# A change to a kernel

A Trainium2 kernel in raw Bass. Each change is traced through the code before it is run; then its result is given, and at the end why.

## The inputs

From the reference program:

~~~python
kernel_name = 'mk_gps_d1_gnn_r16_032e58'
~~~

The reference program's inputs, by name, type and shape:

~~~text
x: float32 [3125, 256]
src: int32 [103125]
dst: int32 [103125]
edge_type_8: int32 [103125]
L0_gnn_weights: float32 [3, 8, 256, 256]
L0_gnn_roots: float32 [3, 256, 256]
L0_gnn_biases: float32 [3, 256]
L0_mix_W_qkv: float32 [256, 384]
L0_mix_W_out: float32 [128, 256]
L0_mix_b_out: float32 [256]
L0_ffn_Wr: float32 [256, 8]
L0_ffn_br: float32 [8]
L0_ffn_ln_g: float32 [8, 256]
L0_ffn_ln_b: float32 [8, 256]
L0_ffn_W1: float32 [8, 256, 1024]
L0_ffn_b1: float32 [8, 1024]
L0_ffn_W2: float32 [8, 1024, 256]
L0_ffn_b2: float32 [8, 256]
~~~

## The kernel

This version passes the check below. Parts that the changes do not touch are left out, as marked.

~~~python
import concourse.bass as bass
from concourse import mybir
from contextlib import ExitStack
F32 = mybir.dt.float32
I32 = mybir.dt.int32
U32 = mybir.dt.uint32
ALU = mybir.AluOpType
ACT = mybir.ActivationFunctionType
AXX = mybir.AxisListType.X
P = 128
N_NODES, D = 3125, 256
KD = D // P
NT = -(-N_NODES // P)
NP = NT * P
LAST = N_NODES - (NT - 1) * P
TG = 5
NG = NT // TG
REL, LAYERS = 8, 3
EDGES = 103125
WIN = 64
GWIN = 400
# ... lines 22 to 31 left out
NO_NODE = 8192.0
HEADS, DH = 4, 32
HID = HEADS * DH
NCH = 8
# ... lines 36 to 45 stand in the diff
    with ctx:
        ctx.enter_context(nc.allow_non_contiguous_dma(reason="short bias and window columns"))
# ... lines 48 to 53 stand in the diff
        ident = sb("ident", [P, P])
        ones = sb("ones", [P, P])
        zcol = sb("zcol", [P, 1])
        iota_w = sb("iota_w", [P, GWIN])
        stats = sb("stats", [P, NT, 6])
        mv = sb("mv", [P, NT, 2])
# ... lines 60 to 65 stand in the diff
        def carve(n):
            a = arena[:, used[0]:used[0] + n]
            used[0] += n
            assert used[0] <= ARENA, used[0]
            return a
        idx_i = carve(EC * P).bitcast(I32)
# ... lines 72 to 99 left out
        used[0] = mark
# ... lines 101 to 103 left out
        ktok = carve(2 * P).rearrange("p (c n) -> p c n", c=2)
        nkmax = carve(1)
        ksum = carve(1)
        krec = carve(1)
# ... lines 108 to 136 stand in the diff
            var_made sd_made rstd_made xn_made xn_turned stage_full
# ... lines 138 to 150 stand in the diff
                return
            eng.wait_ge(S[s] if isinstance(s, str) else s, v)
        def wait_apart(eng, s, v):
            wait(eng, s, v)
            eng.nop(nofuse=True)
        def steps(eng, n, body):
            body(0)
            with eng.Fori(1, n) as i:
                body(i)
        def tile_of(a, t):
            return a[:, bass.ds(t, 1), :].rearrange("p o n -> p (o n)")
# ... lines 162 to 164 left out
        def _(sp):
            sp.dma_start(xtok[:, 0:NT - 1, :], x[0:(NT - 1) * P, :].rearrange("(t p) d -> p t d", p=P)).then_inc(S["x_in"], 16)
            sp.wait_ge(S["pads"], 1)
            sp.dma_start(xtok[0:LAST, NT - 1, :], x[(NT - 1) * P:N_NODES, :]).then_inc(S["x_in"], 16)
            def layer_weights(l):
                for k in range(KD):
# ... lines 171 to 176 stand in the diff
                sp.dma_start(e[:, 0:FULL_C, :], a[0:at0].rearrange("(c p l) -> p c l", p=P, l=P)).then_inc(S["edge_in"], 16)
                sp.dma_start(e[0:FULL_R, FULL_C, :], a[at0:at1].rearrange("(p l) -> p l", l=P)).then_inc(S["edge_in"], 16)
                sp.dma_start(e[FULL_R:FULL_R + 1, FULL_C, 0:REST], a[at1:EDGES].rearrange("(p l) -> p l", p=1)).then_inc(S["edge_in"], 16)
            sp.dma_start(wqkv_sb, wqkv.rearrange("(k p) n -> p k n", p=P)).then_inc(S["mixw_in"], 16)
            sp.dma_start(wout_sb, wout).then_inc(S["mixw_in"], 16)
            sp.dma_start(bout_sb[0:1, :], bout.rearrange("(o n) -> o n", o=1)).then_inc(S["mixw_in"], 16)
            for l in range(LAYERS):
                sp.dma_start(bias_g[:, l, :], gbias[l].rearrange("(k p) -> p k", p=P)).then_inc(S["gb_in"], 16)
            sp.wait_ge(S["edges_made"], 1)
            sp.dma_start(win_dram.rearrange("(c p) -> p c", p=P), e_wini).then_inc(S["win_out"], 16)
            sp.wait_ge(S["win_out"], 16)
            sp.dma_start(win_row[0:1, :], win_dram.rearrange("(o n) -> o n", o=1)).then_inc(S["win_in"], 16)
            for l in range(LAYERS):
                yd = y_dram[l % 2].rearrange("(t p r) d -> p t (r d)", p=P, r=REL)
                def store(t):
                    for c in range(4):
                        wait(sp, "y_act" if c % 2 == 0 else "y_dve", 2 * NT * l + 2 * t + c // 2 + 1)
                        sp.dma_start(yd[:, bass.ds(t, 1), c * 512:(c + 1) * 512].rearrange("p o n -> p (o n)"),
                                     ybuf[:, c, :]).then_inc(s_yst[c], 16)
                steps(sp, NT, store)
                if l + 1 < LAYERS:
                    sp.wait_ge(S["node_mm"], NT * (l + 1))
# ... lines 199 to 221 stand in the diff
            nc.gpsimd.memset(e_src, 0).then_inc(S["pads"], 1)
            nc.gpsimd.memset(e_typ, 0).then_inc(S["pads"], 1)
            nc.gpsimd.memset(e_dst, int(NO_NODE)).then_inc(S["pads"], 1)
# ... lines 225 to 232 stand in the diff
                for c in range(4):
                    pool.wait_ge(s_yst[c], 16 * NT * (l + 1))
                yd = y_dram[l % 2]
                def gather(i):
                    for h in range(2):
                        wait(pool, "ix_ready", 2 * STEPS * l + 2 * i + h + 1)
                        pool.nop(nofuse=True)
                        for j in range(h * HALF, h * HALF + HALF):
                            nc.gpsimd.indirect_dma_start(
# ... lines 242 to 247 stand in the diff
            nc.scalar.activation(rstd[:, :], mv[:, :, 1], ACT.Sqrt).then_inc(S["sd_made"], 1)
            for b, (o, n0, n1) in enumerate(((idx_i, 0, 4), (idx_i, 4, EC), (dloc, 0, 4), (dloc, 4, EC), (dabs, 0, 4), (dabs, 4, EC))):
                act.wait_ge(S["edge_turned"], b + 1)
                nc.scalar.copy(o[:, n0 * P:n1 * P], bank[b][:, 0:(n1 - n0) * P]).then_inc(S["edge_back"], 1)
            act.wait_ge(S["gb_in"], 16 * LAYERS)
            for l in range(LAYERS):
                if l > 0:
                    act.wait_ge(S["layer_done"], l)
                def node_out(i):
                    if l > 0:
                        for j in range(TG):
                            t = TG * i + j
                            wait_apart(act, "node_mm", NT * l + t + 1 - TG)
                            nc.scalar.activation(stage[:, j, :, :], hT_all[:, :, bass.ds(TOK * i + P * j, P)],
                                                 ACT.Relu).then_inc(S["stage_full"], 1)
                    else:
                        for j in range(TG):
                            t = TG * i + j
                            wait(act, "xn_turned", t + 1)
                            wait(act, "node_mm", t + 1 - TG)
                            nc.scalar.copy(stage[:, j, :, :], bank[6 + j % 2][:, 0:D].rearrange("p (k n) -> p k n", k=KD)).then_inc(S["stage_full"], 1)
# ... lines 269 to 279 left out
                if l == 0:
                    act.wait_ge(S["kmax_made"], 1)
                    nc.scalar.activation(kT[:, 0:N_NODES], kT[:, 0:N_NODES], ACT.Exp, bias=nkmax, accum_out=ksum).then_inc(S["kexp_made"], 1)
                def ring(i):
                    for h in range(2):
                        wait(act, "tile_mm", ETILES * l + STEP * i + HALF * (h - 1))
                        nc.scalar.copy(idx_ring[:, h * HALF:(h + 1) * HALF],
                                       idx_i[:, bass.ds(STEP * i + h * HALF, HALF)]).then_inc(S["ix_ready"], 1)
                steps(act, STEPS, ring)
            act.wait_ge(S["layer_done"], LAYERS)
            def sigmoid(i):
                for j in range(TG):
                    wait_apart(act, "sg_turned", TG * i + j + 1 - TG)
                    nc.scalar.activation(yT[:, j, :, :], hT_all[:, :, bass.ds(TOK * i + P * j, P)], ACT.Sigmoid).then_inc(S["sg_made"], 1)
# ... lines 294 to 296 left out
            act.wait_ge(S["sg_turned"], NT)
            def y_back(i):
                for j in range(TG):
                    t = TG * i + j
                    wait(act, "y_turned", t + 1)
                    wait(act, "router_mm", t + 1 - TG)
                    nc.scalar.copy(yT[:, j, :, :], bank[j % 2][:, 0:D].rearrange("p (k n) -> p k n", k=KD)).then_inc(S["y_out"], 1)
# ... lines 304 to 328 stand in the diff
            def link(ins):
                chain[0] += 1
                ins.then_inc(S["chain_v"], 1)
                dve.wait_ge(S["chain_v"], chain[0])
            def fence():
                link(nc.vector.memset(zcol[:, :], 0.0))
            def row_stats(rows):
                with dve.Fori(0, NT) as t:
                    nc.vector.bn_stats(tile_of(stats, t), tile_of(rows, t))
                fence()
                for t in range(NT):
# ... lines 340 to 346 stand in the diff
            link(nc.vector.tensor_copy(e_dstf, e_dst))
            nc.vector.scalar_tensor_tensor(out=e_idx, in0=e_src, scalar=float(REL), in1=e_typ, op0=ALU.mult, op1=ALU.add)
            link(nc.vector.tensor_reduce(out=e_win, in_=e_dstf, op=ALU.min, axis=AXX))
            link(nc.vector.tensor_scalar(e_win, e_win, float(NP - WIN), None, ALU.min))
            nc.vector.tensor_copy(e_wini, e_win).then_inc(S["edges_made"], 1)
            link(nc.vector.tensor_tensor(e_loc, e_dstf, e_win.unsqueeze(2).to_broadcast([P, EC, P]), ALU.subtract))
# ... lines 353 to 355 left out
            nc.vector.tensor_reduce(out=e_viol, in_=e_in.rearrange("p c n -> p (c n)"), op=ALU.add, axis=AXX).then_inc(S["edges_made"], 1)
# ... lines 357 to 360 left out
            for l in range(LAYERS):
                def node_out(i):
                    if l == 0:
                        for j in range(TG):
                            t = TG * i + j
                            wait(dve, "xn_turned", t + 1 - TG)
                            nc.vector.tensor_scalar(xnt[:, j, :], tile_of(xtok, t), mv[:, bass.ds(t, 1), 0],
                                                    rstd[:, bass.ds(t, 1)], ALU.subtract, ALU.mult).then_inc(S["xn_made"], 1)
# ... lines 369 to 380 left out
                if l == 0:
# ... lines 382 to 391 left out
                    for h in range(HEADS):
                        r = slice(h * DH, (h + 1) * DH)
                        last = nc.vector.tensor_copy(ctxT[r, r], bank[2][r, r])
# ... lines 395 to 404 left out
                with dve.If(outside < 1):
# ... lines 406 to 413 left out
                    def adds(i):
                        _, wins = nc.values_load_multi_w_load_instructions(
                            win_row[0:1, bass.ds(STEP * i, STEP)], engines=(dve.engine,), min_val=0, max_val=NP - WIN,
                            skip_runtime_bounds_check_because="clamped when they were made")
                        for h in range(2):
                            for j in range(h * HALF, h * HALF + HALF):
# ... lines 420 to 423 left out
                                nc.vector.tensor_tensor(a, a, bank[j % 2][:, 0:KD * WIN].rearrange("p (k n) -> p k n", k=KD),
                                                        ALU.add).then_inc(S["tile_add"], 1)
# ... lines 426 to 428 left out
                with dve.Else():
                    with dve.Fori(0, ETILES) as n:
                        nc.vector.tensor_copy(gcol[:, 0:1], dabs[:, bass.ds(n, 1)]).then_inc(S["gen_hot"], 1)
                        with dve.Fori(0, NGW) as v:
                            g = (n + ETILES * l) * NGW + v
                            dve.wait_ge(S["gen_hot"], (n + ETILES * l) * (2 * NGW + 1) + v * 2 + 1)
                            nc.vector.tensor_scalar(ghot, iota_w[:, :], gcol[:, 0:1], None, ALU.is_equal).then_inc(S["gen_hot"], 1)
                            dve.wait_ge(S["gen_hot"], (n + ETILES * l) * (2 * NGW + 1) + v * 2 + 2)
                            nc.vector.tensor_scalar(gcol[:, 0:1], gcol[:, 0:1], float(-GWIN), None, ALU.add).then_inc(S["gen_hot"], 1)
                            dve.wait_ge(S["gen_mm"], g + 1)
                            for k in range(KD):
                                a = hT_all[:, k, bass.ds(v * GWIN, GWIN)]
# ... lines 441 to 446 stand in the diff
                    wait(dve, "sg_turned", t + 1)
                    nc.vector.tensor_tensor(tile_of(xtok, t), tile_of(xtok, t), bank[j % 2][:, 0:D], ALU.add).then_inc(S["sg_add"], 1)
            steps(dve, NG, gnn_add)
            dve.wait_ge(S["sg_add"], NT)
            row_stats(xtok)
            dve.wait_ge(S["sd_made"], 2)
            link(nc.vector.reciprocal(rstd[:, :], rstd[:, :]))
            def normed(i, j, s, slot_free):
                t = TG * i + j
                wait(dve, s, slot_free)
                return nc.vector.tensor_scalar(ytok[:, j, :], tile_of(xtok, t), mv[:, bass.ds(t, 1), 0],
                                               rstd[:, bass.ds(t, 1)], ALU.subtract, ALU.mult)
            def y_rows(i):
                for j in range(TG):
                    wait(dve, "y_stats", TG * i + j + 1 - TG)
                    normed(i, j, "y_turned", TG * i + j + 1 - TG).then_inc(S["y_made"], 1)
                for j in range(TG):
                    t = TG * i + j
                    wait(dve, "y_made", t + 1)
                    nc.vector.bn_stats(tile_of(stats, t), ytok[:, j, :]).then_inc(S["y_stats"], 1)
            steps(dve, NG, y_rows)
            fence()
            for t in range(NT):
                nc.vector.bn_aggr(mv2[:, t, :], stats[:, t, :])
            fence()
            nc.vector.tensor_scalar(mv2[:, :, 1], mv2[:, :, 1], EPS, None, ALU.add).then_inc(S["var_made"], 1)
# ... lines 473 to 485 stand in the diff
            dve.wait_ge(S["router_mm"], NT)
            link(nc.vector.tensor_copy(lg, bank[5][:, 0:NT * EXP].rearrange("p (t e) -> p t e", t=NT)))
            link(nc.vector.tensor_reduce(out=rmax, in_=lg, op=ALU.max, axis=AXX))
            nc.vector.tensor_tensor(lg, lg, bc(rmax), ALU.subtract).then_inc(S["router_in"], 1)
            dve.wait_ge(S["router_exp"], 1)
            link(nc.vector.tensor_reduce(out=rsum, in_=pr, op=ALU.add, axis=AXX))
            link(nc.vector.reciprocal(rrec, rsum))
            link(nc.vector.tensor_tensor(pr, pr, bc(rrec), ALU.mult))
            for t in range(NT):
                last = nc.vector.max(top[:, t, :], pr[:, t, :])
            link(last)
            for t in range(NT):
                last = nc.vector.max_index(topi[:, t, :], top[:, t, :], pr[:, t, :])
            link(last)
            link(nc.vector.tensor_copy(topf, topi))
            link(nc.vector.tensor_tensor(rsum, top[:, :, 0], top[:, :, 1], ALU.add))
# ... lines 502 to 549 stand in the diff
                    m = nc.tensor.transpose(bank[b][:, (c - n0) * P:(c - n0 + 1) * P], a[:, c, :], ident[:, :])
                m.then_inc(S["edge_turned"], 1)
            pe.wait_ge(S["edges_made"], 3)
            nc.tensor.matmul(bank[6][:, 0:1], ones[:, :], e_viol, start=True, stop=True).then_inc(S["viol_sum"], 1)
# ... lines 554 to 646 left out
            def gnn_turn(i):
                for j in range(TG):
                    t = TG * i + j
                    wait(pe, "sg_made", t + 1)
                    wait(pe, "sg_add", t if j == 0 else t - 1)
                    for k in range(KD):
                        m = nc.tensor.transpose(bank[j % 2][:, k * P:(k + 1) * P], yT[:, j, k, :], ident[:, :])
                    m.then_inc(S["sg_turned"], 1)
            steps(pe, NG, gnn_turn)
            pe.wait_ge(S["sg_add"], NT)
            pe.wait_ge(S["ffw_in"], 16 * FFW)
            def router(i):
                for j in range(TG):
                    t = TG * i + j
                    wait(pe, "y_made", t + 1)
                    wait(pe, "y_out", t if j == 0 else t - 1)
                    for k in range(KD):
                        m = nc.tensor.transpose(bank[j % 2][:, k * P:(k + 1) * P], ytok[:, j, k * P:(k + 1) * P], ident[:, :])
                    m.then_inc(S["y_turned"], 1)
                for j in range(TG):
                    t = TG * i + j
                    wait(pe, "y_out", t + 1)
                    o = bank[5][:, bass.ds(t * EXP, EXP)]
                    for k in range(KD):
# ... lines 671 to 739 stand in the diff
def kernel(**inputs):
    import numpy as _np
    import concourse.bacc as _bacc
# ... lines 743 to 754 left out
~~~

## The check

Each version is built for the chip and then run in the instruction-level simulator with its race detector on. The run must end, and the outputs must be finite and agree with the reference within bounds. A version can fail by a data race, a semaphore race, a deadlock, NaN or inf, wrong values, a read of memory that it has not written, or a refusal by the build. The simulator fills memory that was never written with NaN and refuses most reads of bytes that still belong to an earlier tile. The race detector takes semaphore waits and drains, with what follows from them, as order. Queue order serves between TensorE's matmuls and transposes, except in the row-tile case below; on another engine it does not order a compute instruction's write after an earlier compute instruction's read, whatever the distance. It also counts as data races, when nothing orders them, two engines on one PSUM bank and 32-partition quadrant, reads included; two matmuls from different row tiles of one tiling mode into one bank and quadrant; and two Pool instructions in which different Q7 cores both read or both write the same 16 partitions, the cores being counted from each operand's start partition. A wait on an engine's compute instruction covers its earlier compute instructions. Most reads of SBUF or PSUM bytes last written under another tensor's name are refused, padding included.

## Change 1, to the kernel above

~~~diff
--- before.py
+++ after.py
@@ -36,10 +36,14 @@
 EXP, HF = 8, 1024
 HC = HF // P
 TOK = TG * P
-HTOK = TOK // 2
+TOPK = 2
+SLOT_T = (TOPK * N_NODES + EXP * (P - 1)) // P
+SLOT_T += SLOT_T % 2
+SLOTS = SLOT_T * P
+XS_T = SLOT_T + 2
 EPS = 1e-5
-ARENA = 37500
-FFW = 3 * EXP + 3
+ARENA = 38300
+FFW = 2 * EXP + 3
 def gps_layer(nc, x, src, dst, etype, gw, groots, gbias, wqkv, wout, bout,
               Wr, br, ln_g, ln_b, W1, b1, W2, b2, out):
     ctx = ExitStack()
@@ -48,6 +52,9 @@
         def sb(name, shape, dt=F32):
             return ctx.enter_context(nc.sbuf_tensor(name, shape, dt))
         y_dram = [nc.dram_tensor(f"y_dram{i}", (NP * REL, D), F32).ap() for i in range(2)]
+        xs_dram = nc.dram_tensor("xs_dram", (XS_T * P, D), F32).ap()
+        ys_dram = nc.dram_tensor("ys_dram", (SLOTS + P, D), F32).ap()
+        b1_dram = nc.dram_tensor("b1_dram", (EXP, HF), F32).ap()
         win_dram = nc.dram_tensor("win_dram", (EC * P,), I32).ap()
         xtok = sb("xtok", [P, NT, D])
         hT_all = sb("hT_all", [P, KD, NP])
@@ -60,6 +67,11 @@
         rstd = sb("rstd", [P, NT])
         mv2 = sb("mv2", [P, NT, 2])
         rstd2 = sb("rstd2", [P, NT])
+        zrow = sb("zrow", [P, D])
+        tri = sb("tri", [P, P])
+        node_in = sb("node_in", [P, NT])
+        pad_pos = sb("pad_pos", [P, NT])
+        pos = sb("pos", [P, TOPK, NT], I32)
         flag = sb("flag", [P, 1], I32)
         arena = sb("arena", [P, ARENA])
         used = [0]
@@ -108,29 +120,49 @@
         ctxT = carve(P)
         mctx = carve(D)
         used[0] = 0
-        w1s = [carve(KD * HF).rearrange("p (k n) -> p k n", k=KD) for _ in range(2)]
-        w2s = [carve(HC * D).rearrange("p (k n) -> p k n", k=HC) for _ in range(2)]
-        hid = [carve(HC * HTOK).rearrange("p (k n) -> p k n", k=HC) for _ in range(2)]
+        w2a = carve(EXP * HC * D).rearrange("p (q e n) -> p q (e n)", e=EXP, q=HC)
+        w1a = carve(EXP * KD * HF).rearrange("p (k e n) -> p k (e n)", e=EXP, k=KD)
         gcols = carve(EXP * KD).rearrange("p (e k) -> p e k", e=EXP)
         bcols = carve(EXP * KD).rearrange("p (e k) -> p e k", e=EXP)
-        b1cols = carve(EXP * HC).rearrange("p (e k) -> p e k", e=EXP)
-        b1fold = carve(2 * HC).rearrange("p (s k) -> p s k", s=2)
+        bsel = carve(EXP * KD * EXP).rearrange("p (e k f) -> p e k f", e=EXP, k=KD)
+        b1_sb = carve(HF)
+        xnt_b1 = b1_sb
         wr_sb = carve(KD * EXP).rearrange("p (k n) -> p k n", k=KD)
         br_sb = carve(EXP)
-        b2_sb = carve(D)
         lg = carve(NT * EXP).rearrange("p (t e) -> p t e", t=NT)
         pr = carve(NT * EXP).rearrange("p (t e) -> p t e", t=NT)
-        gate = carve(NT * EXP).rearrange("p (t e) -> p t e", t=NT)
-        hit = carve(NT * EXP).rearrange("p (t e) -> p t e", t=NT)
+        hit = [carve(NT * EXP).rearrange("p (t e) -> p t e", t=NT) for _ in range(TOPK)]
+        chosen = carve(NT * EXP).rearrange("p (t e) -> p t e", t=NT)
         top = carve(NT * 8).rearrange("p (t e) -> p t e", t=NT)
         topi = carve(NT * 8).bitcast(U32).rearrange("p (t e) -> p t e", t=NT)
-        topf = carve(NT * 8).rearrange("p (t e) -> p t e", t=NT)
+        topf = pr
         rmax = carve(NT)
         rsum = carve(NT)
         rrec = carve(NT)
-        gateT = carve(2 * P).rearrange("p (c n) -> p c n", c=2)
+        cnt_i = carve(EXP).bitcast(I32)
+        ntl = carve(EXP)
+        tend = carve(EXP)
+        sbase = carve(EXP)
+        slot_exp = carve(XS_T).bitcast(I32)
+        slot_expf = carve(XS_T)
+        spos = carve(NT)
         ytok = carve(TG * D).rearrange("p (c n) -> p c n", c=TG)
         yT = carve(TG * KD * P).rearrange("p (c k n) -> p c k n", c=TG, k=KD)
+        used[0] -= TG * KD * P
+        before = carve(NT * EXP).rearrange("p (t e) -> p t e", t=NT)
+        tile_cnt = carve(EXP * NT).rearrange("p (e t) -> p e t", t=NT)
+        upto = carve(EXP * NT).rearrange("p (e t) -> p e t", t=NT)
+        past = carve(XS_T * EXP).rearrange("p (s e) -> p s e", s=XS_T)
+        xrow = hT_all[:, :, :].rearrange("p k n -> p (k n)").rearrange("p (t d) -> p t d", d=D)
+        hflat = hT_all[:, :, :].rearrange("p k n -> p (k n)")
+        hrow = hflat[:, 0:HF]
+        hTq = hflat[:, HF:2 * HF].rearrange("p (q n) -> p q n", q=HC)
+        b1t = [hflat[:, (2 + i) * HF:(3 + i) * HF] for i in range(2)]
+        b2t = [hflat[:, 4 * HF + i * D:4 * HF + (i + 1) * D] for i in range(2)]
+        xs = [ytok[:, i, :] for i in range(2)]
+        orow = [ytok[:, 2 + i, :] for i in range(2)]
+        xsT = [yT[:, i, :, :] for i in range(2)]
+        back = [w2a[:, q, 0:TG * D].rearrange("p (j d) -> p j d", j=TG) for q in range(4)]
         bank = [ctx.enter_context(nc.psum_tensor(f"bank{i}", [P, 512], F32)) for i in range(8)]
         names = """x_in edge_in gb_in wrel_in mixw_in ffw_in win_out win_in out_st
             const pads edges_made edge_turned edge_back viol_sum flag_set
@@ -138,13 +170,18 @@
             y_mm y_act y_dve node_mm root_out qkv_out
             ix_ready tile_mm hot_ready tile_add gen_hot gen_mm gen_add layer_done
             kmax_made kexp_made k_turned k_out ctx_mm ctx_out mctx_mm mctx_out mix_mm mix_add
-            sg_made sg_turned sg_add y_made y_stats y_turned y_out xn2_made xn2_turned xn2_out
-            router_mm router_in router_exp gates_made gate_turned gate_out b2_mm b2_add
-            fold_w fold_mm fold_b hid_mm hid_act out_mm out_acc chain_v chain_p""".split()
+            sg_made sg_turned sg_add y_made y_stats y_turned y_out xn2_made
+            router_mm router_in router_exp b1_mm b1_out b1_st sel_made sel_mm slots_made w_scaled bsel_made zero_st
+            scat_st xs_turned xs_back hid_mm hid_pre hid_act hid_turned hid_back_v hid_back_s out_mm out_back
+            combined chain_v""".split()
         S = {n: ctx.enter_context(nc.semaphore(n)) for n in names}
         s_gath = [ctx.enter_context(nc.semaphore(f"gath{j}")) for j in range(STEP)]
         s_yst = [ctx.enter_context(nc.semaphore(f"y_stored{c}")) for c in range(4)]
-        s_w = [ctx.enter_context(nc.semaphore(f"expert_in{c}")) for c in range(2)]
+        s_wexp = [ctx.enter_context(nc.semaphore(f"w{c}_in")) for c in (1, 2)]
+        s_xs = [ctx.enter_context(nc.semaphore(f"xs_in{c}")) for c in range(2)]
+        s_bias = [ctx.enter_context(nc.semaphore(f"bias_in{c}")) for c in range(2)]
+        s_ys = [ctx.enter_context(nc.semaphore(f"ys_out{c}")) for c in range(2)]
+        s_back = [ctx.enter_context(nc.semaphore(f"back_in{c}")) for c in range(4)]
         block = ctx.enter_context(nc.Block())
         def wait(eng, s, v):
             if isinstance(v, int) and v <= 0:
@@ -171,6 +208,8 @@
                     sp.dma_start(wrel[:, k, :].rearrange("p (r n) -> p r n", r=REL), w_rel[l][:, k]).then_inc(S["wrel_in"], 16)
                 sp.dma_start(wroot, w_root[l]).then_inc(S["wrel_in"], 16)
             layer_weights(0)
+            sp.wait_ge(S["const"], 8)
+            sp.dma_start(xs_dram.rearrange("(t p) d -> p t d", p=P), zrow[:, :].unsqueeze(1).to_broadcast([P, XS_T, D])).then_inc(S["zero_st"], 16)
             sp.wait_ge(S["pads"], 4)
             at0, at1 = FULL_C * P * P, FULL_C * P * P + FULL_R * P
             for a, e in ((src, e_src), (dst, e_dst), (etype, e_typ)):
@@ -199,23 +238,59 @@
                     layer_weights(l + 1)
             for c in range(4):
                 sp.wait_ge(s_yst[c], 16 * NT * LAYERS)
-            sp.wait_ge(S["layer_done"], LAYERS)
-            for a, b in ((gcols, ln_g.rearrange("e (k p) -> p e k", p=P)), (bcols, ln_b.rearrange("e (k p) -> p e k", p=P)),
-                         (b1cols, b1.rearrange("e (k p) -> p e k", p=P))):
+            sp.wait_ge(S["node_mm"], NT * LAYERS)
+            for k in range(KD):
+                sp.dma_start(w1a[:, k, :].rearrange("p (e n) -> p e n", e=EXP),
+                             W1.rearrange("e (k p) n -> k p e n", p=P)[k]).then_inc(s_wexp[0], 16)
+            for a, b in ((gcols, ln_g.rearrange("e (k p) -> p e k", p=P)), (bcols, ln_b.rearrange("e (k p) -> p e k", p=P))):
                 for e in range(EXP):
                     sp.dma_start(a[:, e, :], b[:, e, :]).then_inc(S["ffw_in"], 16)
             sp.dma_start(wr_sb, Wr.rearrange("(k p) n -> p k n", p=P)).then_inc(S["ffw_in"], 16)
             sp.dma_start(br_sb[0:1, :], br.rearrange("(o n) -> o n", o=1)).then_inc(S["ffw_in"], 16)
-            sp.dma_start(b2_sb[0:EXP, :], b2).then_inc(S["ffw_in"], 16)
-            for e in range(EXP):
-                if e >= 2:
-                    sp.wait_ge(S["out_acc"], NT * (e - 1))
-                sp.dma_start(w1s[e % 2], W1[e].rearrange("(k p) n -> p k n", p=P)).then_inc(s_w[e % 2], 16)
-                sp.dma_start(w2s[e % 2], W2[e].rearrange("(k p) n -> p k n", p=P)).then_inc(s_w[e % 2], 16)
-            sp.wait_ge(S["out_acc"], NT * EXP)
-            sp.dma_start(out[0:(NT - 1) * P, :].rearrange("(t p) d -> p t d", p=P), xtok[:, 0:NT - 1, :]).then_inc(S["out_st"], 16)
-            sp.dma_start(out[(NT - 1) * P:N_NODES, :], xtok[0:LAST, NT - 1, :]).then_inc(S["out_st"], 16)
-            sp.wait_ge(S["out_st"], 32)
+            sp.dma_start(b1_sb[0:EXP, :], b1).then_inc(S["ffw_in"], 16)
+            sp.wait_ge(S["layer_done"], LAYERS)
+            for q in range(HC):
+                sp.dma_start(w2a[:, q, :].rearrange("p (e n) -> p e n", e=EXP),
+                             W2.rearrange("e (q p) n -> q p e n", p=P)[q]).then_inc(s_wexp[1], 16)
+            sp.wait_ge(S["b1_out"], 2)
+            sp.dma_start(b1_dram, xnt_b1[0:EXP, :]).then_inc(S["b1_st"], 16)
+            sp.wait_ge(S["b1_st"], 16)
+            sp.wait_ge(S["slots_made"], 2)
+            sp.wait_ge(S["scat_st"], 16 * TOPK * NT)
+            def load_rows(s, c):
+                sp.dma_start(xs[c], xs_dram.rearrange("(t p) d -> p t d", p=P)[:, bass.ds(s, 1), :].rearrange("p o d -> p (o d)")).then_inc(s_xs[c], 16)
+            def load_bias(s, c):
+                e = sp.value_load(slot_exp[0:1, bass.ds(s, 1)], min_val=0, max_val=EXP - 1)
+                sp.dma_start(b1t[c], b1_dram[bass.ds(e, 1), :].to_broadcast([P, HF])).then_inc(s_bias[c], 16)
+                sp.dma_start(b2t[c], b2[bass.ds(e, 1), :].to_broadcast([P, D])).then_inc(s_bias[c], 16)
+            for c in range(2):
+                load_rows(c, c)
+                load_bias(c, c)
+            def feed(i):
+                for c in range(2):
+                    s = 2 * i + c
+                    sp.wait_ge(S["xs_turned"], s + 1)
+                    load_rows(s + 2, c)
+                for c in range(2):
+                    s = 2 * i + c
+                    sp.wait_ge(S["out_back"], s + 1)
+                    sp.dma_start(ys_dram[0:SLOTS, :].rearrange("(t p) d -> p t d", p=P)[:, bass.ds(s, 1), :].rearrange("p o d -> p (o d)"), orow[c]).then_inc(s_ys[c], 16)
+                    load_bias(s + 2, c)
+            feed(0)
+            with sp.Fori(1, SLOT_T // 2) as i:
+                feed(i)
+            for c in range(2):
+                sp.wait_ge(s_ys[c], 16 * (SLOT_T // 2))
+                sp.wait_ge(s_xs[c], 16 * (SLOT_T // 2 + 1))
+                sp.wait_ge(s_bias[c], 32 * (SLOT_T // 2 + 1))
+            for g in range(NG):
+                sp.wait_ge(S["combined"], TOPK * TG * (g + 1))
+                if g < NG - 1:
+                    sp.dma_start(out[g * TOK:(g + 1) * TOK, :].rearrange("(t p) d -> p t d", p=P), xtok[:, g * TG:(g + 1) * TG, :]).then_inc(S["out_st"], 16)
+                else:
+                    sp.dma_start(out[g * TOK:(NT - 1) * P, :].rearrange("(t p) d -> p t d", p=P), xtok[:, g * TG:NT - 1, :]).then_inc(S["out_st"], 16)
+                    sp.dma_start(out[(NT - 1) * P:N_NODES, :], xtok[0:LAST, NT - 1, :]).then_inc(S["out_st"], 16)
+            sp.wait_ge(S["out_st"], 16 * (NG + 1))
         @block.gpsimd
         def _(pool):
             nc.gpsimd.memset(xtok[:, NT - 1, :], 0.0).then_inc(S["pads"], 1)
@@ -225,8 +300,14 @@
             nc.gpsimd.memset(ones[:, :], 1.0).then_inc(S["const"], 1)
             nc.gpsimd.iota(iota_w[:, :], [[1, GWIN]], base=0, channel_multiplier=0,
                            allow_small_or_imprecise_dtypes=True).then_inc(S["const"], 1)
+            nc.gpsimd.memset(zrow[:, :], 0.0).then_inc(S["const"], 1)
+            nc.gpsimd.memset(tri[:, :], 1.0).then_inc(S["const"], 1)
+            nc.gpsimd.iota(pad_pos[:, :], [[P, NT]], base=0, channel_multiplier=1,
+                           allow_small_or_imprecise_dtypes=True).then_inc(S["const"], 1)
             nc.gpsimd.memset(ident[:, :], 0.0).then_inc(S["const"], 1)
-            pool.wait_ge(S["const"], 3)
+            pool.wait_ge(S["const"], 6)
+            nc.gpsimd.affine_select(out=tri[:, :], in_=tri[:, :], compare_op=ALU.is_gt, fill=0.0, base=0,
+                                    pattern=[[1, P]], channel_multiplier=-1).then_inc(S["const"], 1)
             nc.gpsimd.affine_select(out=ident[:, :], in_=ident[:, :], compare_op=ALU.not_equal, fill=1.0, base=0,
                                     pattern=[[-1, P]], channel_multiplier=1).then_inc(S["const"], 1)
             for l in range(LAYERS):
@@ -242,6 +323,22 @@
                                 out=gath[:, j, :], out_offset=None, in_=yd,
                                 in_offset=bass.IndirectOffsetOnAxis(ap=idx_ring[:, j:j + 1], axis=0)).then_inc(s_gath[j], 16)
                 steps(pool, STEPS, gather)
+            pool.wait_ge(S["zero_st"], 16)
+            pool.wait_ge(S["slots_made"], 1)
+            for t in range(NT):
+                for c in range(TOPK):
+                    nc.gpsimd.indirect_dma_start(out=xs_dram, out_offset=bass.IndirectOffsetOnAxis(ap=pos[:, c, t:t + 1], axis=0),
+                                                 in_=xrow[:, t, :], in_offset=None).then_inc(S["scat_st"], 16)
+            for c in range(2):
+                pool.wait_ge(s_ys[c], 16 * (SLOT_T // 2))
+            for g in range(NG):
+                for c in range(TOPK):
+                    b = (2 * g + c) % 4
+                    if g >= 2:
+                        pool.wait_ge(S["combined"], TOPK * TG * (g - 1))
+                    for j in range(TG):
+                        nc.gpsimd.indirect_dma_start(out=back[b][:, j, :], out_offset=None, in_=ys_dram,
+                                                     in_offset=bass.IndirectOffsetOnAxis(ap=pos[:, c, g * TG + j:g * TG + j + 1], axis=0)).then_inc(s_back[b], 16)
         @block.scalar
         def _(act):
             act.wait_ge(S["var_made"], 1)
@@ -304,25 +401,29 @@
             steps(act, NG, y_back)
             act.wait_ge(S["var_made"], 3)
             nc.scalar.activation(rstd2[:, :], mv2[:, :, 1], ACT.Sqrt).then_inc(S["sd_made"], 1)
-            def xn2_back(i):
-                for j in range(TG):
-                    wait(act, "xn2_turned", TG * i + j + 1)
-                    nc.scalar.copy(hT_all[:, :, bass.ds(TOK * i + P * j, P)],
-                                   bank[j % 2][:, 0:D].rearrange("p (k n) -> p k n", k=KD)).then_inc(S["xn2_out"], 1)
-            steps(act, NG, xn2_back)
             act.wait_ge(S["router_in"], 1)
             nc.scalar.activation(pr, lg, ACT.Exp).then_inc(S["router_exp"], 1)
+            act.wait_ge(S["b1_mm"], 1)
             for e in range(EXP):
-                act.wait_ge(S["fold_b"], e + 1)
-                base = e * NG * 2 * HC
-                def gelu(i):
+                nc.scalar.activation(w1a[:, 1, e * HF:(e + 1) * HF], w1a[:, 1, e * HF:(e + 1) * HF], ACT.Copy,
+                                     scale=gcols[:, e, 1:2]).then_inc(S["w_scaled"], 1)
+            def rows_back(n, c):
+                act.wait_ge(S["xs_turned"], n + 1)
+                nc.scalar.copy(xsT[c], bank[0][:, 0:D].rearrange("p (k n) -> p k n", k=KD)).then_inc(S["xs_back"], 1)
+            rows_back(0, 0)
+            rows_back(1, 1)
+            def slot(i):
+                for c in range(2):
+                    s = 2 * i + c
                     for h in range(2):
-                        wait(act, "out_mm", NT * e + TG * i - TG + (3 if h == 0 else TG))
-                        for q in range(HC):
-                            wait(act, "hid_mm", base + i * 2 * HC + h * HC + q + 1)
-                            nc.scalar.activation(hid[h][:, q, :], bank[q % 3][:, 0:HTOK], ACT.Gelu,
-                                                 bias=b1fold[:, e % 2, q:q + 1]).then_inc(S["hid_act"], 1)
-                steps(act, NG, gelu)
+                        act.wait_ge(S["hid_pre"], 2 * s + h + 1)
+                        nc.scalar.activation(hrow[:, h * 512:(h + 1) * 512], hrow[:, h * 512:(h + 1) * 512], ACT.Gelu).then_inc(S["hid_act"], 1)
+                    act.wait_ge(S["hid_turned"], 2 * s + 2)
+                    nc.scalar.copy(hTq[:, HC // 2:HC, :], bank[4][:, :].rearrange("p (q n) -> p q n", q=HC // 2)).then_inc(S["hid_back_s"], 1)
+                    rows_back(s + 2, c)
+            slot(0)
+            with act.Fori(1, SLOT_T // 2) as i:
+                slot(i)
         @block.vector
         def _(dve):
             chain = [0]
@@ -340,7 +441,11 @@
                     nc.vector.bn_aggr(mv[:, t, :], stats[:, t, :])
                 fence()
                 nc.vector.tensor_scalar(mv[:, :, 1], mv[:, :, 1], EPS, None, ALU.add).then_inc(S["var_made"], 1)
-            dve.wait_ge(S["const"], 4)
+            dve.wait_ge(S["const"], 8)
+            link(nc.vector.tensor_scalar(node_in[:, :], pad_pos[:, :], float(N_NODES), None, ALU.is_lt))
+            link(nc.vector.tensor_scalar(pad_pos[:, :], pad_pos[:, :], float(SLOTS - (NT - 1) * P), None, ALU.add))
+            link(nc.vector.tensor_scalar(rstd2[:, :], node_in[:, :], -1.0, 1.0, ALU.mult, ALU.add))
+            link(nc.vector.tensor_tensor(pad_pos[:, :], pad_pos[:, :], rstd2[:, :], ALU.mult))
             dve.wait_ge(S["x_in"], 32)
             row_stats(xtok)
             dve.wait_ge(S["edge_in"], 9 * 16)
@@ -441,6 +546,11 @@
                                 nc.vector.tensor_tensor(a, a, bank[k][:, 0:GWIN], ALU.add).then_inc(S["gen_add"], 1)
                             dve.wait_ge(S["gen_add"], (g + 1) * KD)
                 nc.vector.memset(zcol[:, :], 0.0).then_inc(S["layer_done"], 1)
+            dve.wait_ge(S["ffw_in"], 16 * FFW)
+            link(nc.vector.memset(bsel, 0.0))
+            for e in range(EXP):
+                last = nc.vector.tensor_copy(bsel[:, e, :, e], bcols[:, e, :])
+            last.then_inc(S["bsel_made"], 1)
             def gnn_add(i):
                 for j in range(TG):
                     t = TG * i + j
@@ -473,13 +583,16 @@
             dve.wait_ge(S["sd_made"], 3)
             link(nc.vector.reciprocal(rstd2[:, :], rstd2[:, :]))
             dve.wait_ge(S["y_turned"], NT)
+            dve.wait_ge(S["y_stats"], NT)
+            dve.wait_ge(S["sg_turned"], NT)
             def xn2_rows(i):
                 for j in range(TG):
-                    normed(i, j, "xn2_turned", TG * i + j + 1 - TG).then_inc(S["y_made"], 1)
+                    wait(dve, "xn2_made", TG * i + j + 1 - TG)
+                    normed(i, j, "y_turned", 0).then_inc(S["y_made"], 1)
                 for j in range(TG):
                     t = TG * i + j
                     wait(dve, "y_made", NT + t + 1)
-                    nc.vector.tensor_scalar(ytok[:, j, :], ytok[:, j, :], mv2[:, bass.ds(t, 1), 0],
+                    nc.vector.tensor_scalar(tile_of(xrow, t), ytok[:, j, :], mv2[:, bass.ds(t, 1), 0],
                                             rstd2[:, bass.ds(t, 1)], ALU.subtract, ALU.mult).then_inc(S["xn2_made"], 1)
             steps(dve, NG, xn2_rows)
             bc = lambda a: a.unsqueeze(2).to_broadcast([P, NT, EXP])
@@ -502,48 +615,73 @@
             link(nc.vector.reciprocal(rrec, rsum))
             link(nc.vector.tensor_tensor(top[:, :, 0:2], top[:, :, 0:2], rrec.unsqueeze(2).to_broadcast([P, NT, 2]), ALU.mult))
             eid = iota_w[:, 0:EXP].unsqueeze(1).to_broadcast([P, NT, EXP])
-            link(nc.vector.tensor_tensor(gate, eid, bc(topf[:, :, 0]), ALU.is_equal))
-            link(nc.vector.tensor_tensor(gate, gate, bc(top[:, :, 0]), ALU.mult))
-            link(nc.vector.tensor_tensor(hit, eid, bc(topf[:, :, 1]), ALU.is_equal))
-            link(nc.vector.tensor_tensor(hit, hit, bc(top[:, :, 1]), ALU.mult))
-            nc.vector.tensor_tensor(gate, gate, hit, ALU.add).then_inc(S["gates_made"], 1)
-            for t in range(NT):
-                dve.wait_ge(S["gate_turned"], t + 1)
-                if t >= 2:
-                    dve.wait_ge(S["b2_mm"], t - 1)
-                nc.vector.tensor_copy(gateT[0:EXP, t % 2, :], bank[t % 2][0:EXP, 0:P]).then_inc(S["gate_out"], 1)
-                dve.wait_ge(S["b2_mm"], t + 1)
-                nc.vector.tensor_tensor(xtok[:, t, :], xtok[:, t, :], bank[2 + t % 2][:, 0:D], ALU.add).then_inc(S["b2_add"], 1)
-            def fold(e):
-                dve.wait_ge(s_w[e % 2], 32 * (e // 2 + 1))
-                dve.wait_ge(S["fold_mm"], e + 1)
-                if e >= 2:
-                    dve.wait_ge(S["hid_act"], (e - 1) * NG * 2 * HC)
-                for k in range(KD):
-                    nc.vector.tensor_scalar(w1s[e % 2][:, k, :], w1s[e % 2][:, k, :], gcols[:, e, k:k + 1], None,
-                                            ALU.mult).then_inc(S["fold_w"], 1)
-                nc.vector.tensor_tensor(b1fold[:, e % 2, :], b1cols[:, e, :], bank[6][:, 0:HC], ALU.add).then_inc(S["fold_b"], 1)
-            dve.wait_ge(S["ffw_in"], 16 * FFW)
-            dve.wait_ge(S["b2_add"], NT)
-            fold(0)
+            real = bc(node_in[:, :])
+            for c in range(TOPK):
+                link(nc.vector.tensor_tensor(hit[c], eid, bc(topf[:, :, c]), ALU.is_equal))
+            link(nc.vector.tensor_tensor(chosen, hit[0], hit[1], ALU.add))
+            nc.vector.tensor_tensor(chosen, chosen, real, ALU.mult).then_inc(S["sel_made"], 1)
+            dve.wait_ge(S["sel_mm"], 2)
+            link(nc.vector.tensor_copy(before, bank[6][:, 0:NT * EXP].rearrange("p (t e) -> p t e", t=NT)))
+            link(nc.vector.tensor_copy(tile_cnt, bank[7][:, 0:NT * EXP].rearrange("p (t e) -> p e t", t=NT)))
             for e in range(EXP):
-                def accumulate(i):
+                last = nc.vector.tensor_tensor_scan(upto[:, e, :], ones[:, 0:NT], tile_cnt[:, e, :], 0.0, ALU.mult, ALU.add)
+            link(last)
+            link(nc.vector.tensor_scalar(cnt_i, upto[:, :, NT - 1], float(P - 1), None, ALU.add))
+            link(nc.vector.tensor_scalar(cnt_i, cnt_i, 7, None, ALU.arith_shift_right))
+            link(nc.vector.tensor_copy(ntl, cnt_i))
+            link(nc.vector.tensor_tensor_scan(tend, ones[:, 0:EXP], ntl, 0.0, ALU.mult, ALU.add))
+            link(nc.vector.tensor_tensor(sbase, tend, ntl, ALU.subtract))
+            link(nc.vector.tensor_scalar(sbase, sbase, float(P), None, ALU.mult))
+            link(nc.vector.tensor_tensor(upto, upto, tile_cnt, ALU.subtract))
+            link(nc.vector.tensor_tensor(upto, upto, sbase.unsqueeze(2).to_broadcast([P, EXP, NT]), ALU.add))
+            link(nc.vector.tensor_tensor(before, before, upto.rearrange("p e t -> p t e"), ALU.add))
+            for c in range(TOPK):
+                link(nc.vector.tensor_tensor(lg, hit[c], before, ALU.mult))
+                link(nc.vector.tensor_reduce(out=spos, in_=lg, op=ALU.add, axis=AXX))
+                link(nc.vector.tensor_tensor(spos, spos, node_in[:, :], ALU.mult))
+                ins = nc.vector.tensor_tensor(pos[:, c, :], spos, pad_pos[:, :], ALU.add)
+                link(ins) if c == 0 else ins.then_inc(S["slots_made"], 1)
+            link(nc.vector.tensor_tensor(past, iota_w[:, 0:XS_T].unsqueeze(2).to_broadcast([P, XS_T, EXP]),
+                                         tend.unsqueeze(1).to_broadcast([P, XS_T, EXP]), ALU.is_ge))
+            link(nc.vector.tensor_reduce(out=slot_expf, in_=past, op=ALU.add, axis=AXX))
+            nc.vector.tensor_scalar(slot_exp, slot_expf, float(EXP - 1), None, ALU.min).then_inc(S["slots_made"], 1)
+            dve.wait_ge(S["b1_mm"], 1)
+            for h in range(2):
+                nc.vector.tensor_copy(xnt_b1[0:EXP, h * 512:(h + 1) * 512], bank[3 + h][0:EXP, :]).then_inc(S["b1_out"], 1)
+            for e in range(EXP):
+                nc.vector.tensor_scalar(w1a[:, 0, e * HF:(e + 1) * HF], w1a[:, 0, e * HF:(e + 1) * HF], gcols[:, e, 0:1], None,
+                                        ALU.mult).then_inc(S["w_scaled"], 1)
+            def slot(i):
+                for c in range(2):
+                    s = 2 * i + c
+                    wait(dve, "hid_turned", 2 * s)
+                    dve.wait_ge(s_bias[c], i * 32 + 32)
+                    for h in range(2):
+                        dve.wait_ge(S["hid_mm"], 2 * s + h + 1)
+                        nc.vector.tensor_tensor(hrow[:, h * 512:(h + 1) * 512], bank[1 + h][:, :], b1t[c][:, h * 512:(h + 1) * 512],
+                                                ALU.add).then_inc(S["hid_pre"], 1)
+                    dve.wait_ge(S["hid_turned"], 2 * s + 1)
+                    nc.vector.tensor_copy(hTq[:, 0:HC // 2, :], bank[3][:, :].rearrange("p (q n) -> p q n", q=HC // 2)).then_inc(S["hid_back_v"], 1)
+                    dve.wait_ge(S["out_mm"], s + 1)
+                    wait(dve, s_ys[c], i * 16)
+                    nc.vector.tensor_tensor(orow[c], bank[5 + c][:, 0:D], b2t[c], ALU.add).then_inc(S["out_back"], 1)
+            dve.wait_ge(S["scat_st"], 16 * TOPK * NT)
+            slot(0)
+            with dve.Fori(1, SLOT_T // 2) as i:
+                slot(i)
+            for g in range(NG):
+                for c in range(TOPK):
+                    b = (2 * g + c) % 4
+                    dve.wait_ge(s_back[b], 16 * TG * ((2 * g + c) // 4 + 1))
+                    if c:
+                        dve.wait_ge(S["combined"], TG * (2 * g + 1))
                     for j in range(TG):
-                        t = TG * i + j
-                        wait(dve, "out_mm", NT * e + t + 1)
-                        if e:
-                            wait(dve, "out_acc", NT * (e - 1) + t + 1)
-                        nc.vector.scalar_tensor_tensor(out=tile_of(xtok, t), in0=bank[3 + j % 3][:, 0:D],
-                                                       scalar=gate[:, bass.ds(t, 1), e], in1=tile_of(xtok, t),
-                                                       op0=ALU.mult, op1=ALU.add).then_inc(S["out_acc"], 1)
-                accumulate(0)
-                if e + 1 < EXP:
-                    fold(e + 1)
-                with dve.Fori(1, NG) as i:
-                    accumulate(i)
+                        t = g * TG + j
+                        nc.vector.scalar_tensor_tensor(out=xtok[:, t, :], in0=back[b][:, j, :], scalar=top[:, t, c:c + 1],
+                                                       in1=xtok[:, t, :], op0=ALU.mult, op1=ALU.add).then_inc(S["combined"], 1)
         @block.tensor
         def _(pe):
-            pe.wait_ge(S["const"], 4)
+            pe.wait_ge(S["const"], 8)
             pe.wait_ge(S["edges_made"], 2)
             for b, (a, n0, n1) in enumerate(((e_idx, 0, 4), (e_idx, 4, EC), (e_loc, 0, 4), (e_loc, 4, EC), (e_dstf, 0, 4), (e_dstf, 4, EC))):
                 for c in range(n0, n1):
@@ -671,69 +809,68 @@
                         nc.tensor.matmul(o, yT[:, j, k, :], wr_sb[:, k, :], start=k == 0, stop=False)
                     nc.tensor.matmul(o, ones[0:1, :], br_sb[0:1, :], start=False, stop=True).then_inc(S["router_mm"], 1)
             steps(pe, NG, router)
-            def xn2_turn(i):
-                for j in range(TG):
-                    t = TG * i + j
-                    wait(pe, "xn2_made", t + 1)
-                    wait(pe, "xn2_out", t if j == 0 else t - 1)
+            pe.wait_ge(s_wexp[0], 16 * KD)
+            pe.wait_ge(S["bsel_made"], 1)
+            for h in range(2):
+                for e in range(EXP):
                     for k in range(KD):
-                        m = nc.tensor.transpose(bank[j % 2][:, k * P:(k + 1) * P], ytok[:, j, k * P:(k + 1) * P], ident[:, :])
-                    m.then_inc(S["xn2_turned"], 1)
-            pe.wait_ge(S["y_out"], NT)
-            steps(pe, NG, xn2_turn)
-            pe.wait_ge(S["gates_made"], 1)
-            pe.wait_ge(S["xn2_out"], NT)
-            for t in range(NT):
-                if t >= 2:
-                    pe.wait_ge(S["b2_add"], t - 1)
-                nc.tensor.transpose(bank[t % 2][0:EXP, 0:P], gate[:, t, :], ident[:, :]).then_inc(S["gate_turned"], 1)
-                pe.wait_ge(S["gate_out"], t + 1)
-                nc.tensor.matmul(bank[2 + t % 2][:, 0:D], gateT[0:EXP, t % 2, :], b2_sb[0:EXP, :], start=True, stop=True).then_inc(S["b2_mm"], 1)
-            pe.wait_ge(S["b2_add"], NT)
-            def fold(e):
-                pe.wait_ge(s_w[e % 2], 32 * (e // 2 + 1))
-                if e >= 1:
-                    pe.wait_ge(S["fold_b"], e)
-                for q in range(HC):
+                        nc.tensor.matmul(bank[3 + h][0:EXP, :], bsel[:, e, k, :], w1a[:, k, e * HF + h * 512:e * HF + (h + 1) * 512],
+                                         start=e == 0 and k == 0, stop=False)
+                m = nc.tensor.matmul(bank[3 + h][0:EXP, :], ident[0:EXP, 0:EXP], b1_sb[0:EXP, h * 512:(h + 1) * 512],
+                                     start=False, stop=True)
+            m.then_inc(S["b1_mm"], 1)
+            pe.wait_ge(S["sel_made"], 1)
+            flat = chosen.rearrange("p t e -> p (t e)")
+            nc.tensor.matmul(bank[6][:, 0:NT * EXP], tri[:, :], flat, start=True, stop=True).then_inc(S["sel_mm"], 1)
+            nc.tensor.matmul(bank[7][:, 0:NT * EXP], ones[:, :], flat, start=True, stop=True).then_inc(S["sel_mm"], 1)
+            def turn_rows(s, c):
+                wait(pe, "xs_back", s)
+                pe.wait_ge(s_xs[c], 16 * (s // 2 + 1) if isinstance(s, int) else 0)
+                for k in range(KD):
+                    m = nc.tensor.transpose(bank[0][:, k * P:(k + 1) * P], xs[c][:, k * P:(k + 1) * P], ident[:, :])
+                m.then_inc(S["xs_turned"], 1)
+            def hidden(s, c):
+                e = pe.value_load(slot_exp[0:1, bass.ds(s, 1)], min_val=0, max_val=EXP - 1)
+                pe.wait_ge(S["xs_back"], s + 1)
+                for h in range(2):
+                    wait(pe, "hid_pre", 2 * s + h - 1)
                     for k in range(KD):
-                        m = nc.tensor.matmul(bank[6][:, q:q + 1], w1s[e % 2][:, k, q * P:(q + 1) * P], bcols[:, e, k:k + 1],
+                        m = nc.tensor.matmul(bank[1 + h][:, :], xsT[c][:, k, :], w1a[:, k, bass.ds(e * HF + h * 512, 512)],
                                              start=k == 0, stop=k == KD - 1)
-                m.then_inc(S["fold_mm"], 1)
-            fold(0)
-            tiles_of = ((0, 1, 2), (3, 4))
-            for e in range(EXP):
-                pe.wait_ge(S["fold_w"], KD * (e + 1))
-                def experts(i):
+                    m.then_inc(S["hid_mm"], 1)
+            def slot(i):
+                for c in range(2):
+                    s = 2 * i + c
                     for h in range(2):
-                        for q in range(HC):
-                            n = (e * NG * 2 + h) * HC + q + i * 2 * HC
-                            wait(pe, "hid_act", n - 1 if q < 2 else n - 2)
-                            for k in range(KD):
-                                m = nc.tensor.matmul(bank[q % 3][:, 0:HTOK], w1s[e % 2][:, k, q * P:(q + 1) * P],
-                                                     hT_all[:, k, bass.ds(TOK * i + HTOK * h, HTOK)], start=k == 0, stop=k == KD - 1)
-                            m.then_inc(S["hid_mm"], 1)
-                    for j in range(TG):
-                        n = NT * e + TG * i + j
-                        wait(pe, "hid_act", (e * NG * 2 + (1 if j < 2 else 2)) * HC + i * 2 * HC)
-                        wait(pe, "out_acc", n - 1 if j < 2 else n - 2)
-                        segs = token_parts(j)
-                        for q in range(HC):
-                            for (h, a, b, r) in segs:
-                                m = nc.tensor.matmul(bank[3 + j % 3][r:r + b - a, 0:D], hid[h][:, q, a:b], w2s[e % 2][:, q, :],
-                                                     start=q == 0, stop=q == HC - 1)
-                        m.then_inc(S["out_mm"], 1)
-                experts(0)
-                if e + 1 < EXP:
-                    fold(e + 1)
-                with pe.Fori(1, NG) as i:
-                    experts(i)
-def token_parts(j):
-    a, b = j * P, (j + 1) * P
-    if b <= HTOK:
-        return [(0, a, b, 0)]
-    if a >= HTOK:
-        return [(1, a - HTOK, b - HTOK, 0)]
-    return [(0, a, HTOK, 0), (1, 0, b - HTOK, HTOK - a)]
+                        pe.wait_ge(S["hid_act"], 2 * s + h + 1)
+                        wait(pe, "hid_back_s" if h else "hid_back_v", s)
+                        for q in range(HC // 2):
+                            m = nc.tensor.transpose(bank[3 + h][:, q * P:(q + 1) * P], hrow[:, h * 512 + q * P:h * 512 + (q + 1) * P], ident[:, :])
+                        m.then_inc(S["hid_turned"], 1)
+                    hidden(s + 1, 1 - c)
+                    pe.wait_ge(S["xs_back"], s + 2)
+                    pe.wait_ge(s_xs[c], i * 16 + 32)
+                    for k in range(KD):
+                        m = nc.tensor.transpose(bank[0][:, k * P:(k + 1) * P], xs[c][:, k * P:(k + 1) * P], ident[:, :])
+                    m.then_inc(S["xs_turned"], 1)
+                    e = pe.value_load(slot_exp[0:1, bass.ds(s, 1)], min_val=0, max_val=EXP - 1)
+                    pe.wait_ge(S["hid_back_v"], s + 1)
+                    pe.wait_ge(S["hid_back_s"], s + 1)
+                    wait(pe, "out_back", s - 1)
+                    for q in range(HC):
+                        m = nc.tensor.matmul(bank[5 + c][:, 0:D], hTq[:, q, :], w2a[:, q, bass.ds(e * D, D)],
+                                             start=q == 0, stop=q == HC - 1)
+                    m.then_inc(S["out_mm"], 1)
+            pe.wait_ge(S["slots_made"], 2)
+            pe.wait_ge(S["w_scaled"], 2 * EXP)
+            pe.wait_ge(S["b1_out"], 2)
+            pe.wait_ge(s_wexp[1], 16 * HC)
+            turn_rows(0, 0)
+            turn_rows(1, 1)
+            hidden(0, 0)
+            slot(0)
+            with pe.Fori(1, SLOT_T // 2) as i:
+                slot(i)
 _INS = ["x", "src", "dst", "edge_type_8", "L0_gnn_weights", "L0_gnn_roots", "L0_gnn_biases", "L0_mix_W_qkv",
         "L0_mix_W_out", "L0_mix_b_out", "L0_ffn_Wr", "L0_ffn_br", "L0_ffn_ln_g", "L0_ffn_ln_b",
         "L0_ffn_W1", "L0_ffn_b1", "L0_ffn_W2", "L0_ffn_b2"]
~~~

### Trace

1. Hunks in order.
 - Constants: TOPK, SLOT_T, SLOTS, XS_T, ARENA 38300, FFW 19.
 - DRAM: xs_dram, ys_dram, b1_dram. SBUF: zrow, tri, node_in, pad_pos, pos.
 - Arena: w2a, w1a, bsel, b1_sb and routing scratch; hT_all is re-viewed as xrow, hrow, hTq, b1t, b2t; ytok as xs/orow; yT as xsT and scratch; w2a as back.
 - Semaphores are renamed and arrays s_wexp, s_xs, s_bias, s_ys, s_back added.
 - SP: zero store, early W1 load, slot feed, grouped output stores. Pool: constants, scatter, gather. ACT, DVE and PE: slot loops replace the per-expert dense loops.

2. Space. SLOT_T = (6250+1016)//128 = 56, SLOTS = 7168, XS_T = 58. Arena: 16384+16384+32+128+1024+16+8 = 33976. Seven 200-word tables give 35376, then 75+32+116+25 = 35624, and ytok and yT of 1280 each give 38184, under 38300. The scratch over yT is 200*3+464 = 1064, under 1280. SBUF bytes: 153200+51200+3828+1936+4 = 210168, against about 212992 usable. It fits, with room for small padding.

3. Constants. Pool increments `const` for ones, iota_w, zrow, tri, pad_pos, ident, making 6, then waits 6, then two selects make 8. Consumers wait 8. `ffw_in`: 8+8+wr+br+b1 = 19 = FFW. Both agree.

4. Early W1 load. SP waits `S["node_mm"], NT * LAYERS` and the y stores, but not yet layer_done, then writes arena words 16384 to 32768 and the small tables. Is an edge buffer there? The GNN carve lines are left out; this stays open and no fault is drawn from it.

5. Routing. `chosen` is masked by node_in; `tri` gives the strict prefix within a tile, `ones` the tile totals. upto minus tile_cnt plus sbase gives exclusive bases. Counts are rounded up by (cnt+127)>>7. The sum of tiles is at most 56, so the slots suffice. `slot_exp` is clamped to 7, so slots 56 and 57 load a legal expert. `topf = pr` is written only after the linked max_index.

6. b1 fold. PE accumulates bsel by w1a into banks 3 and 4, then identity by b1. ACT and DVE scale w1a only after b1_mm; both contribute to `w_scaled`, and the wait is for all 16. SP stores b1_dram after b1_out 2. Closed.

7. Slot pipeline, trip 0. turn_rows(0,0) needs s_xs[0] 16; turn_rows(1,1) needs xs_back 1 and s_xs[1] 16. hidden(0) waits xs_back 1. DVE waits s_bias[0] 32 and hid_mm 1, writes hrow, ACT gelus, PE waits hid_act 1 and transposes to bank 3. hidden(1) waits hid_pre 1 then 2, so banks 1 and 2 are free. Row tile 2 needs xs_back 2 and s_xs[0] 32, which feed(0) issued on xs_turned 1. The output matmul waits hid_back_v and hid_back_s of 1. Trip 10, c=1: s=21, hidden(22) waits hid_pre 43 and 44. The trip ends with out_mm 22. Last, i=27: s=55, hidden(56) waits hid_pre 111 and 112, both met; load_rows reaches 57, the last of the 58 tiles. No cycle appears.

8. Slot buffers. Can b1t be reloaded too early? load_bias(s+2) follows `out_back` s+1, after DVE's reads. Can orow be overwritten? DVE waits `s_ys[c], i * 16`. xsT[c] is rewritten after xs_turned s+3, which PE issues after hidden(s)'s matmuls; the Trainium skill's TensorE page says matmuls complete in program order. s_xs, s_bias and s_ys each have their next increment issued only after the previous wait's consumer, so no count mixes.

9. Aliases of hT_all. xrow is written after sg_turned NT. hrow and b1t overwrite xrow tiles: DVE and SP both wait `scat_st` 16*50 = 800 first. back over w2a: Pool waits both s_ys totals of 448, which follow all out_mm. Closed.

10. Scatter. Pool loops t, c with only `.then_inc(S["scat_st"], 16)` between DMAs and no wait. Do two name the same rows? Real tokens have unique slots. For padding nodes `spos` is multiplied by node_in = 0 and `pad_pos` is added for both c. In t=24, p=53..127, pad_pos = p+3072+4096 = 7221..7295, for c=0 and c=1 alike. So the scatters (24,0) and (24,1) both write xs_dram rows 7221 to 7295. The DMA page of the Trainium skill states that two DMAs through one engine or queue are not ordered, and that only the completion semaphore orders them. No wait lies between. Equal data does not remove the conflict: this is an unordered pair of DRAM writes. If the detector takes the whole of xs_dram as the target, the earlier pairs collide as well.

11. Gather. Stores write `ys_dram[0:SLOTS, :]`, 56 tiles, rows 0..7167. Group 4, j=4 gathers pos[:, c, 24], whose padding partitions name rows 7221..7295. Who writes these? Nobody: only xs_dram is zeroed. They are NaN-filled. The output store takes `xtok[0:LAST, NT - 1, :]`, so out itself stays finite, yet the read is of unwritten DRAM.

12. Combine order. Second-expert adds wait combined TG*(2g+1); s_back[b] waits 80 then 160 and so on, and reissue waits combined 10(g-1). Sound.

13. Weighing. Two defects share the padding rows: the doubled unordered scatter into xs_dram (step 10) and, later, the gather of unwritten ys_dram rows (step 11). Both occur on every schedule; the scatter is met first. The forecast is a data race, with the unwritten read as the runner-up. A pass remains possible if indirect DRAM targets are not compared and dead NaN rows are tolerated.

Verdict before the run: it fails with a data race (chance of passing: 30 in 100).

### Result

The version failed with a data race.

~~~text
RaceCondition: Single-core race (core 0)
WRITE(xs_dram) without proper synchronization with prior op WRITE(xs_dram) that updates scat_st to 784, but this WRITE only waited on scat_st >= 0. Both are SDMA packets (numbered per (queue, engine) ring, over the whole run, in the order their producers registered them): prior is packet #2478 on SWDGE queue 0 (qPoolDynamic) engine 5; current is packet #2479 on SWDGE queue 0 (qPoolDynamic) engine 5: same ring (engine 5), but no packet from #2478 up to (not including) #2479 carries DMB or WB, and a bit on the later packet itself orders nothing before it. Remedy: DMB or WB on the earlier packet  [cut]
Prior Instruction I-876 :  PL DMACopy out=[dt.float32@xs_dram_set:[[256, 7424], [1, 256]]] in=[dt.float32@hT_all_set+6144:[[6400, 128], [1, 256]], dt.int32@pos_set+24:[[50, 128], [1, 1]], R[Pool_last_index_874]] queue=qPoolDynamic mode=Copy oob_is_err=True cce_op=AluOpType.bypass single_packet=False ant_dge_precooked=False  update:S[scat_st]+=16
Current Instruction I-879 :  PL DMACopy out=[dt.float32@xs_dram_set:[[256, 7424], [1, 256]]] in=[dt.float32@hT_all_set+6144:[[6400, 128], [1, 256]], dt.int32@pos_set+49:[[50, 128], [1, 1]], R[Pool_last_index_877]] queue=qPoolDynamic mode=Copy oob_is_err=True cce_op=AluOpType.bypass single_packet=False ant_dge_precooked=False  update:S[scat_st]+=16
~~~

## Trying a fix

Step 10 found this. In tile 24, `pos` at +24 (I-876) and +49 (I-879) names rows 7221 to 7295 twice; packets #2478 and #2479 share engine 5, and the prior reaches 784 unwaited. The repair tried scatters only the `LAST` real rows; step 11's gather gets the same limit.

~~~diff
--- before.py
+++ after.py
@@ -328,6 +328,7 @@
             for t in range(NT):
                 for c in range(TOPK):
-                    nc.gpsimd.indirect_dma_start(out=xs_dram, out_offset=bass.IndirectOffsetOnAxis(ap=pos[:, c, t:t + 1], axis=0),
-                                                 in_=xrow[:, t, :], in_offset=None).then_inc(S["scat_st"], 16)
+                    rows = LAST if t == NT - 1 else P
+                    nc.gpsimd.indirect_dma_start(out=xs_dram, out_offset=bass.IndirectOffsetOnAxis(ap=pos[0:rows, c, t:t + 1], axis=0),
+                                                 in_=xrow[0:rows, t, :], in_offset=None).then_inc(S["scat_st"], 16)
             for c in range(2):
                 pool.wait_ge(s_ys[c], 16 * (SLOT_T // 2))
@@ -338,6 +339,7 @@
                         pool.wait_ge(S["combined"], TOPK * TG * (g - 1))
                     for j in range(TG):
-                        nc.gpsimd.indirect_dma_start(out=back[b][:, j, :], out_offset=None, in_=ys_dram,
-                                                     in_offset=bass.IndirectOffsetOnAxis(ap=pos[:, c, g * TG + j:g * TG + j + 1], axis=0)).then_inc(s_back[b], 16)
+                        rows = LAST if g * TG + j == NT - 1 else P
+                        nc.gpsimd.indirect_dma_start(out=back[b][0:rows, j, :], out_offset=None, in_=ys_dram,
+                                                     in_offset=bass.IndirectOffsetOnAxis(ap=pos[0:rows, c, g * TG + j:g * TG + j + 1], axis=0)).then_inc(s_back[b], 16)
         @block.scalar
         def _(act):
~~~

The 53 real nodes of tile 24 have distinct slots, so no two scatters share a row, and the gather names only stored rows. DMA counts stay at 50 scatters and 5 gathers per buffer, so every wait still fits. The combine reads finite older data in partitions 53 to 127 of the last tile, which the output drops. The risks are the build's handling of a 53-row indirect DMA and a later fault that the race hid; a pass is more likely. Chance of passing: 77 in 100.

The patched version passed the check.

The pass shows that the detector finds no unordered pair once tile 24 scatters only its 53 real rows; the patched version was not run on a chip. Limiting the rows is not the only repair: a wait for `scat_st` 784 before the last scatter would also order this pair, but that was not run. The patch cures the overlap, adds no wait and gives up nothing of the change. The spare-row offsets in `pad_pos` and the spare `P` rows of `ys_dram` now serve no DMA and could go. The gather hunk was not tested alone, so its need is not proven.

## Why change 1 failed

The deciding rule is that of the message and of the DMA page of the Trainium skill: a packet's write is not ordered after an earlier packet's write, even on one ring, when no packet from the earlier one up to the later one carries DMB or WB, and a wait on the first DMA's full completion count orders them. Before the change no feed-forward row was placed through a computed index, so padding nodes had no DRAM row to share.

By the code, a chip would not get wrong results from this pair: both writes copy the same `xrow[:, 24, :]` partitions to the same rows, and readers wait for `16 * TOPK * NT`, so either order leaves the same bytes. This is the checker's objection only.

The trace in hindsight. Step 10 decided it, with the exact rows and pair. Its conditional doubt is settled: the detector compared actual rows, since it first complained at the 49th and 50th scatters. Step 11's gather of unwritten `ys_dram` rows was never run by itself; the patched version lacks it, because its last gathers name only the `LAST` real nodes. Step 4 rested on left-out carve lines and stayed open; the patched version keeps that early W1 load, and the check accepts it.

To carry over. When a scatter sends padding entries to spare rows, compute those rows for every DMA issued without a wait between, and check that no two share a row and that every spare row gathered later has been written.
